# A change to a kernel

A Trainium2 kernel in Tile. Each change is traced through the code before it is run; then its result is given, and at the end why.

## The inputs

The reference program's inputs, by name, type and shape:

~~~text
x: float32 [8, 100, 512]
ctx_1024: float32 [8, 722, 512]
L0_xattn_Wq: float32 [512, 512]
L0_xattn_bq: float32 [512]
L0_xattn_Wk: float32 [512, 512]
L0_xattn_bk: float32 [512]
L0_xattn_Wv: float32 [512, 512]
L0_xattn_bv: float32 [512]
L0_xattn_Wo: float32 [512, 512]
L0_xattn_bo: float32 [512]
L0_ffn_theta: float32 [512, 512]
L0_ffn_phi: float32 [512, 512]
L0_ffn_theta_noise: float32 [512, 512]
L0_ffn_phi_noise: float32 [512, 512]
~~~

## The kernel

This version passes the check below.

~~~python
import math
from contextlib import ExitStack
import concourse.bass as bass
import concourse.tile as tile
from concourse import mybir
from concourse.bass import ds
from concourse.masks import make_identity
from concourse._compat import with_exitstack
FP = mybir.dt.float32
I32 = mybir.dt.int32
AF = mybir.ActivationFunctionType
ALU = mybir.AluOpType
AX = mybir.AxisListType
PSUM = bass.MemoryType.PSUM
B, Q, S, DM = 8, 100, 722, 512
H, HD = 16, 32
P = 128
NG = DM // P
HG = P // HD
NR = HG * Q
NFULL = NR // P
LEFT = NR - NFULL * P
NT = NG * NFULL + 1
SH = S // 2
CK = 121
NC = 6
SP = CK * NC
GT = NFULL * 2 + 1
SCALE = HD ** -0.5
EPS = 1e-5
N_NEWTON = 5
N_NEWTON_ALL = 20
RESIDUAL = 4e-6
TWO_PI = 2.0 * math.pi
INV_2PI = 1.0 / TWO_PI
C1 = 6.28125
C2 = 1.93500518798828125e-3
C3 = TWO_PI - C1 - C2
MAGIC = 1.5 * 2.0 ** 23
@with_exitstack
def xattn_ffn(
    ctx: ExitStack,
    tc: tile.TileContext,
    x: bass.AP,
    ctxT: bass.AP,
    wq: bass.AP,
    bq: bass.AP,
    wk: bass.AP,
    bk: bass.AP,
    wv: bass.AP,
    bv: bass.AP,
    wo: bass.AP,
    bo: bass.AP,
    theta: bass.AP,
    phi: bass.AP,
    theta_noise: bass.AP,
    phi_noise: bass.AP,
    out: bass.AP,
):
    nc = tc.nc
    const = ctx.enter_context(tc.tile_pool(name="const", bufs=1))
    big = ctx.enter_context(tc.tile_pool(name="big", bufs=1))
    vpool = ctx.enter_context(tc.tile_pool(name="vpool", bufs=2))
    rows = ctx.enter_context(tc.tile_pool(name="rows", bufs=1))
    work = ctx.enter_context(tc.tile_pool(name="work", bufs=2))
    small = ctx.enter_context(tc.tile_pool(name="small", bufs=4))
    ps_sc = ctx.enter_context(tc.tile_pool(name="ps_sc", bufs=2, space=PSUM))
    ps_tr = ctx.enter_context(tc.tile_pool(name="ps_tr", bufs=1, space=PSUM))
    ps_m = ctx.enter_context(tc.tile_pool(name="ps_m", bufs=2, space=PSUM))
    ident = const.tile([P, P], FP, name="ident")
    make_identity(nc, ident)
    eps_t = const.tile([P, 1], FP, name="eps_t")
    nc.vector.memset(eps_t, EPS)
    half_pi = const.tile([P, 1], FP, name="half_pi")
    nc.vector.memset(half_pi, math.pi / 2)
    zero_b = const.tile([P, 1], FP, name="zero_b")
    nc.vector.memset(zero_b, 0.0)
    seg = const.tile([P, GT, 8], FP, name="seg")
    nc.vector.memset(seg, 1.0)
    nc.vector.memset(seg[:, :, 0:1], 0.0)
    inv_j = const.tile([P, GT, 8], FP, name="inv_j")
    for j in range(8):
        nc.vector.memset(inv_j[:, :, j : j + 1], 1.0 / (j + 1))
    resid = const.tile([P, B, NT], FP, name="resid")
    def load_w(w, name):
        t = const.tile([P, NG, DM], FP, name=name)
        nc.sync.dma_start(t, w.rearrange("(c p) f -> p c f", p=P))
        return t
    def load_bias_T(b, name):
        t = const.tile([P, NG], FP, name=name)
        nc.sync.dma_start(t, b)
        return t
    def load_bias_row(b, name):
        t = const.tile([P, DM], FP, name=name)
        nc.sync.dma_start(t, b.partition_broadcast(P))
        return t
    x_tiles = {}
    def load_x(b):
        x_t = rows.tile([Q, DM], FP, name="x_t", bufs=3)
        nc.sync.dma_start(x_t, x[ds(b, 1)].rearrange("o q d -> q (o d)"))
        return x_t
    def load_ctx(b):
        c_t = big.tile([P, NG, S], FP, name="c_t")
        nc.sync.dma_start(c_t, ctxT[ds(b, 1)].rearrange("o (c p) s -> p (o c) s", p=P))
        return c_t
    x_first = load_x(0)
    wq_sb = load_w(wq, "wq_sb")
    bq_sb = load_bias_T(bq, "bq_sb")
    c_first = load_ctx(0)
    wk_sb = load_w(wk, "wk_sb")
    bk_sb = load_bias_T(bk, "bk_sb")
    wv_sb = load_w(wv, "wv_sb")
    bv_sb = load_bias_row(bv, "bv_sb")
    bo_sb = load_bias_row(bo, "bo_sb")
    cos_sb = load_w(theta, "cos_sb")
    sin_sb = load_w(phi, "sin_sb")
    wo_sb = load_w(wo, "wo_sb")
    qb = const.tile([P, NG, NR + HD - LEFT], FP, name="qb")
    nc.gpsimd.memset(qb, 0.0)
    sbuf3 = [const.tile([P, GT, SP], FP, name=f"scores{i}") for i in range(3)]
    for t in sbuf3:
        nc.gpsimd.memset(t[:, :, S:], 0.0)
    def phases(w_sb, noise, quarter, bias_t, lo, hi):
        nv = noise.rearrange("(c p) f -> p c f", p=P)
        for c in range(NG):
            a = w_sb[:, c, :]
            n_t = work.tile([P, DM], FP, name="n_t")
            nc.sync.dma_start(n_t, nv[:, c, :])
            nc.gpsimd.tensor_tensor(a, a, n_t, ALU.add)
            nc.gpsimd.tensor_scalar(n_t, a, INV_2PI, quarter, ALU.mult, ALU.add)
            nc.gpsimd.tensor_scalar(n_t, n_t, MAGIC, 1.0, ALU.add, ALU.mult)
            nc.gpsimd.tensor_scalar(n_t, n_t, -MAGIC, -1.0, ALU.add, ALU.mult)
            for part in (C1, C2, C3):
                m_t = work.tile([P, DM], FP, name="m_t", bufs=1)
                nc.gpsimd.tensor_scalar(m_t, n_t, part, 1.0, ALU.mult, ALU.mult)
                nc.gpsimd.tensor_tensor(a, a, m_t, ALU.add)
            nc.gpsimd.tensor_scalar(a, a, hi, lo, ALU.min, ALU.max)
        for c in range(NG):
            nc.scalar.activation(w_sb[:, c, :], w_sb[:, c, :], AF.Sin, bias=bias_t)
    def layernorm(x_t):
        st = small.tile([Q, 6], FP, name="st")
        nc.vector.bn_stats(st, x_t)
        mv = small.tile([Q, 2], FP, name="mv")
        nc.vector.bn_aggr(mv, st)
        sd = small.tile([Q, 1], FP, name="sd")
        nc.scalar.activation(sd, mv[:, 1:2], AF.Sqrt, bias=eps_t[:Q])
        rs = small.tile([Q, 1], FP, name="rs")
        nc.vector.reciprocal(rs, sd)
        h_t = rows.tile([Q, DM], FP, name="h_t")
        nc.vector.tensor_scalar(h_t, x_t, mv[:, 0:1], rs, ALU.subtract, ALU.mult)
        pt = ps_m.tile([P, NG, P], FP, name="pm")
        for c in range(NG):
            nc.tensor.transpose(pt[:, c, :Q], h_t[:, c * P : (c + 1) * P], ident[:Q, :Q])
        hT = work.tile([P, NG, Q], FP, name="hT", bufs=1)
        nc.scalar.copy(hT, pt[:, :, :Q])
        return hT
    def prep(b, st, load=True):
        def loads():
            if load:
                st["x"] = load_x(b)
                st["c"] = load_ctx(b)
        def queries():
            hT = layernorm(st["x"])
            nc.gpsimd.tensor_tensor(st["x"], st["x"], bo_sb[:Q], ALU.add)
            pq = ps_m.tile([P, NG, P], FP, name="pm")
            for g in range(NG):
                for c in range(NG):
                    nc.tensor.matmul(
                        pq[:, g, :Q],
                        lhsT=wq_sb[:, c, g * P : (g + 1) * P],
                        rhs=hT[:, c, :],
                        start=(c == 0),
                        stop=(c == NG - 1),
                    )
            for j in range(HG):
                r = slice(j * HD, (j + 1) * HD)
                nc.vector.tensor_tensor(
                    qb[r, :, j * Q : (j + 1) * Q],
                    pq[r, :, :Q],
                    bq_sb[r, :, None].to_broadcast([HD, NG, Q]),
                    ALU.add,
                )
        def keys(g):
            if g == 0:
                st["k"] = big.tile([P, NG, S], FP, name="k_t")
            pk = ps_sc.tile([P, 2, 512], FP, name="psc")
            for i in range(2):
                for c in range(NG):
                    nc.tensor.matmul(
                        pk[:, i, :SH],
                        lhsT=wk_sb[:, c, g * P : (g + 1) * P],
                        rhs=st["c"][:, c, i * SH : (i + 1) * SH],
                        start=(c == 0),
                        stop=(c == NG - 1),
                    )
            nc.scalar.activation(
                st["k"][:, g, :].rearrange("p (i s) -> p i s", i=2),
                pk[:, :, :SH],
                AF.Identity,
                bias=bk_sb[:, g : g + 1],
            )
        def values(c):
            if c == 0:
                st["v"] = vpool.tile([P, NC, DM], FP, name="v_t")
            n = min(CK, S - c * CK)
            pv = ps_m.tile([P, DM], FP, name="pm")
            for k in range(NG):
                nc.tensor.matmul(
                    pv[:n],
                    lhsT=st["c"][:, k, c * CK : c * CK + n],
                    rhs=wv_sb[:, k, :],
                    start=(k == 0),
                    stop=(k == NG - 1),
                )
            nc.vector.tensor_tensor(st["v"][:n, c, :], pv[:n], bv_sb[:n], ALU.add)
        pieces = [loads, queries]
        pieces += [lambda g=g: keys(g) for g in range(NG)]
        pieces += [lambda c=c: values(c) for c in range(NC)]
        return pieces
    def tiles_of(half):
        t = [(g, c) for g in (2 * half, 2 * half + 1) for c in range(NFULL)]
        return t + [(None, NFULL)] if half else t
    def fill_tile(st, gr, i):
        g, c = gr["tiles"][i]
        psc = ps_sc.tile([P, 2, 512], FP, name="psc")
        for k in range(2):
            if g is not None:
                nc.tensor.matmul(
                    psc[:, k, :SH],
                    lhsT=qb[:, g, c * P : (c + 1) * P],
                    rhs=st["k"][:, g, k * SH : (k + 1) * SH],
                    start=True,
                    stop=True,
                )
            else:
                for gg in range(NG):
                    nc.tensor.matmul(
                        psc[gg * HD : (gg + 1) * HD, k, :SH],
                        lhsT=qb[:, gg, NFULL * P : NFULL * P + HD],
                        rhs=st["k"][:, gg, k * SH : (k + 1) * SH],
                        start=True,
                        stop=True,
                    )
        top = gr["top"]
        nc.vector.max(top[:, i, :], psc[:, :, :SH])
        m_t = small.tile([P, 1], FP, name="m1")
        nc.vector.tensor_scalar(m_t, top[:, i, 0:1], SCALE, None, ALU.mult)
        nc.scalar.activation(
            gr["y"][:, i, :S].rearrange("p (k s) -> p k s", k=2),
            psc[:, :, :SH],
            AF.Identity,
            bias=m_t,
            scale=-SCALE,
        )
    def new_group(half, buf):
        return {
            "tiles": tiles_of(half),
            "y": sbuf3[buf],
            "top": small.tile([P, GT, 8], FP, name="top"),
        }
    def start_group(gr):
        n = len(gr["tiles"])
        top = gr["top"]
        y8 = small.tile([P, GT, 8], FP, name="y8")
        nc.vector.tensor_tensor(
            y8[:, :n], top[:, :n, 0:1].to_broadcast([P, n, 8]), top[:, :n], ALU.subtract
        )
        cs = small.tile([P, GT, 8], FP, name="cs")
        nc.vector.tensor_tensor_scan(
            cs[:, :n].rearrange("p t j -> p (t j)"),
            seg[:, :n].rearrange("p t j -> p (t j)"),
            y8[:, :n].rearrange("p t j -> p (t j)"),
            0.0,
            ALU.mult,
            ALU.add,
        )
        nc.vector.tensor_scalar(cs[:, :n], cs[:, :n], SCALE, 1.0, ALU.mult, ALU.add)
        nc.vector.tensor_tensor(cs[:, :n], cs[:, :n], inv_j[:, :n], ALU.mult)
        u = small.tile([P, GT], FP, name="u")
        nc.vector.tensor_reduce(u[:, :n], cs[:, :n], AX.X, ALU.min)
        gr["u"] = u
    def newton(gr):
        n = len(gr["tiles"])
        u = gr["u"]
        s_t = small.tile([P, GT], FP, name="s_t")
        n_t = small.tile([P, GT], FP, name="cnt")
        for i in range(n):
            y = gr["y"][:, i, :S]
            ja = work.tile([P, S], FP, name="ja", bufs=1)
            nc.scalar.activation(
                ja, y, AF.Relu, bias=u[:, i : i + 1], scale=-1.0, accum_out=s_t[:, i : i + 1]
            )
            jv = work.tile([P, S], FP, name="jv", bufs=1)
            nc.vector.tensor_scalar(
                jv, y, u[:, i : i + 1], None, ALU.is_lt, ALU.add, accum_out=n_t[:, i : i + 1]
            )
        r = small.tile([P, GT], FP, name="r")
        nc.vector.reciprocal(r[:, :n], n_t[:, :n])
        d = small.tile([P, GT], FP, name="d")
        nc.vector.scalar_tensor_tensor(
            d[:, :n], s_t[:, :n], -1.0, r[:, :n], ALU.add, ALU.mult
        )
        u2 = small.tile([P, GT], FP, name="u")
        nc.vector.tensor_tensor(u2[:, :n], u[:, :n], d[:, :n], ALU.subtract)
        gr["u"] = u2
    def weights_tile(gr, i, sums):
        y = gr["y"][:, i, :]
        nc.scalar.activation(
            y[:, :S],
            y[:, :S],
            AF.Relu,
            bias=gr["u"][:, i : i + 1],
            scale=-1.0,
            accum_out=sums,
        )
        ptr = ps_tr.tile([P, 2, 512], FP, name="ptr")
        for c in range(NC):
            nc.tensor.transpose(
                ptr[:CK, c // 3, (c % 3) * P : (c % 3 + 1) * P],
                y[:, c * CK : (c + 1) * CK],
                ident,
            )
        aT = work.tile([P, NC, P], FP, name="aT")
        nc.vector.tensor_copy(
            aT[:CK].rearrange("p (k c) r -> p k (c r)", k=2), ptr[:CK, :, : 3 * P]
        )
        return aT
    def values_tile(st, gr, i, aT):
        g, c = gr["tiles"][i]
        oT = st["oT"]
        def product(dst, gg, lo, n):
            for k in range(NC):
                m = min(CK, S - k * CK)
                nc.tensor.matmul(
                    dst,
                    lhsT=st["v"][:m, k, gg * P : (gg + 1) * P],
                    rhs=aT[:m, k, lo : lo + n],
                    start=(k == 0),
                    stop=(k == NC - 1),
                )
        last = HG - 1
        if g is None:
            po = ps_m.tile([P, NG, P], FP, name="pm")
            for gg in range(NG):
                product(po[:, gg, :LEFT], gg, gg * HD, LEFT)
            nc.scalar.copy(oT[last * HD :, :, Q - LEFT :], po[last * HD :, :, :LEFT])
            return
        if c == 0:
            gr["po"] = ps_m.tile([P, DM], FP, name="pm")
        po = gr["po"]
        product(po[:, c * P : (c + 1) * P], g, 0, P)
        if c == NFULL - 1:
            for j in range(HG):
                n = Q if j < last else Q - LEFT
                nc.scalar.copy(
                    oT[j * HD : (j + 1) * HD, g, :n],
                    po[j * HD : (j + 1) * HD, j * Q : j * Q + n],
                )
    def tail(b, st):
        def residual():
            py = ps_m.tile([P, DM], FP, name="pm")
            for g in range(NG):
                nc.tensor.matmul(
                    py[:Q],
                    lhsT=st["oT"][:, g, :],
                    rhs=wo_sb[:, g, :],
                    start=(g == 0),
                    stop=(g == NG - 1),
                )
            nc.vector.tensor_tensor(st["x"], py[:Q], st["x"], ALU.add)
        def norm():
            st["hT"] = layernorm(st["x"])
        def ffn():
            sq = []
            for w_sb in (cos_sb, sin_sb):
                pr = ps_m.tile([P, DM], FP, name="pm")
                for c in range(NG):
                    nc.tensor.matmul(
                        pr[:Q],
                        lhsT=st["hT"][:, c, :],
                        rhs=w_sb[:, c, :],
                        start=(c == 0),
                        stop=(c == NG - 1),
                    )
                s_t = rows.tile([Q, DM], FP, name="sq", bufs=3)
                nc.scalar.activation(s_t, pr[:Q], AF.Square)
                sq.append(s_t)
            st["sq"] = sq
        def result():
            a, s_t = st["sq"]
            nc.gpsimd.tensor_tensor(a, a, s_t, ALU.add)
            nc.scalar.activation(a, a, AF.Sqrt)
            nc.gpsimd.tensor_tensor(a, a, st["x"], ALU.add)
            nc.gpsimd.dma_start(out[ds(b, 1)].rearrange("o q d -> q (o d)"), a)
        return [residual, norm, ffn, result]
    def fill_half(st, gr, prev=None):
        n = len(gr["tiles"])
        fin = finish_steps(*prev) if prev else []
        for k in range(max(n, len(fin))):
            if k < len(fin):
                fin[k]()
            if k < n:
                fill_tile(st, gr, k)
        start_group(gr)
    def finish_steps(b, st, gr, first):
        n = len(gr["tiles"])
        hold = {}
        def step(i):
            if i < n:
                hold[i] = weights_tile(gr, i, resid[:, b, first + i : first + i + 1])
            if i > 0:
                values_tile(st, gr, i - 1, hold.pop(i - 1))
        return [lambda i=i: step(i) for i in range(n + 1)]
    nA = len(tiles_of(0))
    st = {"x": x_first, "c": c_first}
    for piece in prep(0, st, load=False):
        piece()
    grA, grB = new_group(0, 0), new_group(1, 1)
    fill_half(st, grA)
    fill_half(st, grB)
    todo = [
        lambda: phases(cos_sb, theta_noise, 0.25, half_pi, -4.7123884, 1.5707960),
        lambda: phases(sin_sb, phi_noise, 0.0, zero_b, -3.1415925, 3.1415925),
    ]
    for b in range(B):
        nxt = {}
        if b + 1 < B:
            todo += prep(b + 1, nxt)
        slots = 2 * N_NEWTON
        done = 0
        for k in range(slots):
            newton((grA, grB)[k % 2])
            want = -(-len(todo) * (k + 1) // slots)
            while done < want:
                todo[done]()
                done += 1
        st["oT"] = work.tile([P, NG, Q], FP, name="oT")
        if b + 1 < B:
            nA_, nB_ = new_group(0, (2 * b + 2) % 3), new_group(1, (2 * b + 3) % 3)
            fill_half(nxt, nA_, (b, st, grA, 0))
            fill_half(nxt, nB_, (b, st, grB, nA))
        else:
            for f in finish_steps(b, st, grA, 0) + finish_steps(b, st, grB, nA):
                f()
        todo = tail(b, st)
        if b + 1 < B:
            st, grA, grB = nxt, nA_, nB_
    for piece in todo:
        piece()
_ARGS = [
    "x", "ctx_1024", "L0_xattn_Wq", "L0_xattn_bq", "L0_xattn_Wk", "L0_xattn_bk", "L0_xattn_Wv",
    "L0_xattn_bv", "L0_xattn_Wo", "L0_xattn_bo", "L0_ffn_theta", "L0_ffn_phi",
    "L0_ffn_theta_noise", "L0_ffn_phi_noise",
]
def kernel(**inputs):
    import numpy as np
    import concourse.bacc as bacc
    from concourse.bass_utils import run_bass_kernel_spmd
    nc = bacc.Bacc("TRN2", target_bir_lowering=False, num_devices=1)
    arrays, args = {}, []
    for name in _ARGS:
        a = np.asarray(inputs[name])
        if name == "ctx_1024":
            a = a.transpose(0, 2, 1)
        elif name in ("L0_xattn_bq", "L0_xattn_bk"):
            a = a.reshape(NG, P).T
        a = np.ascontiguousarray(a)
        arrays[f"in_{name}"] = a
        args.append(
            nc.dram_tensor(f"in_{name}", a.shape, mybir.dt.from_np(a.dtype), kind="ExternalInput").ap()
        )
    args.append(nc.dram_tensor("out_0", (B, Q, DM), FP, kind="ExternalOutput").ap())
    with tile.TileContext(nc) as tc:
        xattn_ffn(tc, *args)
    r = run_bass_kernel_spmd(nc, [arrays], core_ids=[0])
    return r.results[0]["out_0"]
~~~

## The check

Each version is built for the chip and then run in the instruction-level simulator with its race detector on. The run must end, and the outputs must be finite and agree with the reference within bounds. A version can fail by a data race, a semaphore race, a deadlock, NaN or inf, wrong values, a read of memory that it has not written, or a refusal by the build. The simulator fills memory that was never written with NaN and refuses most reads of bytes that still belong to an earlier tile. Tile gives a tile its slot at its first write; tiles of one tag take their slots in the order in which the code first writes them, while other ready work may be reordered; a deadlock over slots is found when the kernel is built.

## Change 1, to the kernel above

~~~diff
--- before.py
+++ after.py
@@ -60,7 +60,7 @@
     nc = tc.nc
     const = ctx.enter_context(tc.tile_pool(name="const", bufs=1))
     big = ctx.enter_context(tc.tile_pool(name="big", bufs=1))
-    vpool = ctx.enter_context(tc.tile_pool(name="vpool", bufs=2))
+    vpool = ctx.enter_context(tc.tile_pool(name="vpool", bufs=3))
     rows = ctx.enter_context(tc.tile_pool(name="rows", bufs=1))
     work = ctx.enter_context(tc.tile_pool(name="work", bufs=2))
     small = ctx.enter_context(tc.tile_pool(name="small", bufs=4))
@@ -115,23 +115,24 @@
     cos_sb = load_w(theta, "cos_sb")
     sin_sb = load_w(phi, "sin_sb")
     wo_sb = load_w(wo, "wo_sb")
-    qb = const.tile([P, NG, NR + HD - LEFT], FP, name="qb")
-    nc.gpsimd.memset(qb, 0.0)
-    sbuf3 = [const.tile([P, GT, SP], FP, name=f"scores{i}") for i in range(3)]
-    for t in sbuf3:
+    qb = [const.tile([P, 2, NR + HD - LEFT], FP, name=f"qb{i}") for i in range(2)]
+    for t in qb:
+        nc.gpsimd.memset(t, 0.0)
+    scores = [const.tile([P, GT, SP], FP, name=f"scores{i}") for i in range(3)]
+    for t in scores:
         nc.gpsimd.memset(t[:, :, S:], 0.0)
     def phases(w_sb, noise, quarter, bias_t, lo, hi):
         nv = noise.rearrange("(c p) f -> p c f", p=P)
         for c in range(NG):
             a = w_sb[:, c, :]
-            n_t = work.tile([P, DM], FP, name="n_t")
+            n_t = rows.tile([P, DM], FP, name="n_t", tag="sq", bufs=3)
             nc.sync.dma_start(n_t, nv[:, c, :])
             nc.gpsimd.tensor_tensor(a, a, n_t, ALU.add)
             nc.gpsimd.tensor_scalar(n_t, a, INV_2PI, quarter, ALU.mult, ALU.add)
             nc.gpsimd.tensor_scalar(n_t, n_t, MAGIC, 1.0, ALU.add, ALU.mult)
             nc.gpsimd.tensor_scalar(n_t, n_t, -MAGIC, -1.0, ALU.add, ALU.mult)
             for part in (C1, C2, C3):
-                m_t = work.tile([P, DM], FP, name="m_t", bufs=1)
+                m_t = rows.tile([P, DM], FP, name="m_t", tag="sq", bufs=3)
                 nc.gpsimd.tensor_scalar(m_t, n_t, part, 1.0, ALU.mult, ALU.mult)
                 nc.gpsimd.tensor_tensor(a, a, m_t, ALU.add)
             nc.gpsimd.tensor_scalar(a, a, hi, lo, ALU.min, ALU.max)
@@ -151,75 +152,76 @@
         pt = ps_m.tile([P, NG, P], FP, name="pm")
         for c in range(NG):
             nc.tensor.transpose(pt[:, c, :Q], h_t[:, c * P : (c + 1) * P], ident[:Q, :Q])
-        hT = work.tile([P, NG, Q], FP, name="hT", bufs=1)
+        hT = work.tile([P, NG, Q], FP, name="hT")
         nc.scalar.copy(hT, pt[:, :, :Q])
         return hT
-    def prep(b, st, load=True):
-        def loads():
-            if load:
-                st["x"] = load_x(b)
-                st["c"] = load_ctx(b)
-        def queries():
-            hT = layernorm(st["x"])
-            nc.gpsimd.tensor_tensor(st["x"], st["x"], bo_sb[:Q], ALU.add)
-            pq = ps_m.tile([P, NG, P], FP, name="pm")
-            for g in range(NG):
-                for c in range(NG):
-                    nc.tensor.matmul(
-                        pq[:, g, :Q],
-                        lhsT=wq_sb[:, c, g * P : (g + 1) * P],
-                        rhs=hT[:, c, :],
-                        start=(c == 0),
-                        stop=(c == NG - 1),
-                    )
-            for j in range(HG):
-                r = slice(j * HD, (j + 1) * HD)
-                nc.vector.tensor_tensor(
-                    qb[r, :, j * Q : (j + 1) * Q],
-                    pq[r, :, :Q],
-                    bq_sb[r, :, None].to_broadcast([HD, NG, Q]),
-                    ALU.add,
-                )
-        def keys(g):
-            if g == 0:
-                st["k"] = big.tile([P, NG, S], FP, name="k_t")
-            pk = ps_sc.tile([P, 2, 512], FP, name="psc")
-            for i in range(2):
-                for c in range(NG):
-                    nc.tensor.matmul(
-                        pk[:, i, :SH],
-                        lhsT=wk_sb[:, c, g * P : (g + 1) * P],
-                        rhs=st["c"][:, c, i * SH : (i + 1) * SH],
-                        start=(c == 0),
-                        stop=(c == NG - 1),
-                    )
-            nc.scalar.activation(
-                st["k"][:, g, :].rearrange("p (i s) -> p i s", i=2),
-                pk[:, :, :SH],
-                AF.Identity,
-                bias=bk_sb[:, g : g + 1],
-            )
-        def values(c):
-            if c == 0:
-                st["v"] = vpool.tile([P, NC, DM], FP, name="v_t")
-            n = min(CK, S - c * CK)
-            pv = ps_m.tile([P, DM], FP, name="pm")
-            for k in range(NG):
+    def loads(b, st):
+        st["x"] = load_x(b)
+        st["c"] = load_ctx(b)
+    def norm(st):
+        st["hT"] = layernorm(st["x"])
+        nc.gpsimd.tensor_tensor(st["x"], st["x"], bo_sb[:Q], ALU.add)
+    def queries(st, half):
+        pq = ps_m.tile([P, NG, P], FP, name="pm")
+        for k in range(2):
+            g = 2 * half + k
+            for c in range(NG):
                 nc.tensor.matmul(
-                    pv[:n],
-                    lhsT=st["c"][:, k, c * CK : c * CK + n],
-                    rhs=wv_sb[:, k, :],
-                    start=(k == 0),
-                    stop=(k == NG - 1),
-                )
-            nc.vector.tensor_tensor(st["v"][:n, c, :], pv[:n], bv_sb[:n], ALU.add)
-        pieces = [loads, queries]
-        pieces += [lambda g=g: keys(g) for g in range(NG)]
-        pieces += [lambda c=c: values(c) for c in range(NC)]
-        return pieces
+                    pq[:, k, :Q],
+                    lhsT=wq_sb[:, c, g * P : (g + 1) * P],
+                    rhs=st["hT"][:, c, :],
+                    start=(c == 0),
+                    stop=(c == NG - 1),
+                )
+        for j in range(HG):
+            r = slice(j * HD, (j + 1) * HD)
+            nc.vector.tensor_tensor(
+                qb[half][r, :, j * Q : (j + 1) * Q],
+                pq[r, :2, :Q],
+                bq_sb[r, 2 * half : 2 * half + 2, None].to_broadcast([HD, 2, Q]),
+                ALU.add,
+            )
+    def keys(st, g):
+        if g % 2 == 0:
+            st["k", g // 2] = big.tile([P, 2, S], FP, name=f"k_t{g // 2}")
+        pk = ps_sc.tile([P, 2, 512], FP, name="psc")
+        for i in range(2):
+            for c in range(NG):
+                nc.tensor.matmul(
+                    pk[:, i, :SH],
+                    lhsT=wk_sb[:, c, g * P : (g + 1) * P],
+                    rhs=st["c"][:, c, i * SH : (i + 1) * SH],
+                    start=(c == 0),
+                    stop=(c == NG - 1),
+                )
+        nc.scalar.activation(
+            st["k", g // 2][:, g % 2, :].rearrange("p (i s) -> p i s", i=2),
+            pk[:, :, :SH],
+            AF.Identity,
+            bias=bk_sb[:, g : g + 1],
+        )
+    def values(st, c):
+        if c == 0:
+            st["v"] = vpool.tile([P, NC, DM], FP, name="v_t")
+        n = min(CK, S - c * CK)
+        pv = ps_m.tile([P, DM], FP, name="pm")
+        for k in range(NG):
+            nc.tensor.matmul(
+                pv[:n],
+                lhsT=st["c"][:, k, c * CK : c * CK + n],
+                rhs=wv_sb[:, k, :],
+                start=(k == 0),
+                stop=(k == NG - 1),
+            )
+        nc.vector.tensor_tensor(st["v"][:n, c, :], pv[:n], bv_sb[:n], ALU.add)
+    def prep(b, st, half):
+        ks = [lambda g=g: keys(st, g) for g in (2 * half, 2 * half + 1)]
+        if half == 0:
+            return [lambda: norm(st), lambda: queries(st, 0), *ks]
+        return [lambda: queries(st, 1), *ks] + [lambda c=c: values(st, c) for c in range(NC)]
     def tiles_of(half):
         t = [(g, c) for g in (2 * half, 2 * half + 1) for c in range(NFULL)]
-        return t + [(None, NFULL)] if half else t
+        return [(None, NFULL), *t] if half else t
     def fill_tile(st, gr, i):
         g, c = gr["tiles"][i]
         psc = ps_sc.tile([P, 2, 512], FP, name="psc")
@@ -227,8 +229,8 @@
             if g is not None:
                 nc.tensor.matmul(
                     psc[:, k, :SH],
-                    lhsT=qb[:, g, c * P : (c + 1) * P],
-                    rhs=st["k"][:, g, k * SH : (k + 1) * SH],
+                    lhsT=qb[g // 2][:, g % 2, c * P : (c + 1) * P],
+                    rhs=st["k", g // 2][:, g % 2, k * SH : (k + 1) * SH],
                     start=True,
                     stop=True,
                 )
@@ -236,8 +238,8 @@
                 for gg in range(NG):
                     nc.tensor.matmul(
                         psc[gg * HD : (gg + 1) * HD, k, :SH],
-                        lhsT=qb[:, gg, NFULL * P : NFULL * P + HD],
-                        rhs=st["k"][:, gg, k * SH : (k + 1) * SH],
+                        lhsT=qb[gg // 2][:, gg % 2, NFULL * P :],
+                        rhs=st["k", gg // 2][:, gg % 2, k * SH : (k + 1) * SH],
                         start=True,
                         stop=True,
                     )
@@ -255,7 +257,7 @@
     def new_group(half, buf):
         return {
             "tiles": tiles_of(half),
-            "y": sbuf3[buf],
+            "y": scores[buf],
             "top": small.tile([P, GT, 8], FP, name="top"),
         }
     def start_group(gr):
@@ -281,28 +283,29 @@
         gr["u"] = u
     def newton(gr):
         n = len(gr["tiles"])
-        u = gr["u"]
         s_t = small.tile([P, GT], FP, name="s_t")
-        n_t = small.tile([P, GT], FP, name="cnt")
-        for i in range(n):
-            y = gr["y"][:, i, :S]
+        n_t = small.tile([P, GT], FP, name="n_t")
+        def sums(i):
+            y, u = gr["y"][:, i, :S], gr["u"][:, i : i + 1]
             ja = work.tile([P, S], FP, name="ja", bufs=1)
             nc.scalar.activation(
-                ja, y, AF.Relu, bias=u[:, i : i + 1], scale=-1.0, accum_out=s_t[:, i : i + 1]
+                ja, y, AF.Relu, bias=u, scale=-1.0, accum_out=s_t[:, i : i + 1]
             )
             jv = work.tile([P, S], FP, name="jv", bufs=1)
             nc.vector.tensor_scalar(
-                jv, y, u[:, i : i + 1], None, ALU.is_lt, ALU.add, accum_out=n_t[:, i : i + 1]
-            )
-        r = small.tile([P, GT], FP, name="r")
-        nc.vector.reciprocal(r[:, :n], n_t[:, :n])
-        d = small.tile([P, GT], FP, name="d")
-        nc.vector.scalar_tensor_tensor(
-            d[:, :n], s_t[:, :n], -1.0, r[:, :n], ALU.add, ALU.mult
-        )
-        u2 = small.tile([P, GT], FP, name="u")
-        nc.vector.tensor_tensor(u2[:, :n], u[:, :n], d[:, :n], ALU.subtract)
-        gr["u"] = u2
+                jv, y, u, None, ALU.is_lt, ALU.add, accum_out=n_t[:, i : i + 1]
+            )
+        def update():
+            r = small.tile([P, GT], FP, name="r")
+            nc.vector.reciprocal(r[:, :n], n_t[:, :n])
+            d = small.tile([P, GT], FP, name="d")
+            nc.vector.scalar_tensor_tensor(
+                d[:, :n], s_t[:, :n], -1.0, r[:, :n], ALU.add, ALU.mult
+            )
+            u = small.tile([P, GT], FP, name="u")
+            nc.vector.tensor_tensor(u[:, :n], gr["u"][:, :n], d[:, :n], ALU.subtract)
+            gr["u"] = u
+        return [lambda i=i: sums(i) for i in range(n)] + [update]
     def weights_tile(gr, i, sums):
         y = gr["y"][:, i, :]
         nc.scalar.activation(
@@ -368,21 +371,20 @@
                     stop=(g == NG - 1),
                 )
             nc.vector.tensor_tensor(st["x"], py[:Q], st["x"], ALU.add)
-        def norm():
-            st["hT"] = layernorm(st["x"])
         def ffn():
+            hT = layernorm(st["x"])
             sq = []
             for w_sb in (cos_sb, sin_sb):
                 pr = ps_m.tile([P, DM], FP, name="pm")
                 for c in range(NG):
                     nc.tensor.matmul(
                         pr[:Q],
-                        lhsT=st["hT"][:, c, :],
+                        lhsT=hT[:, c, :],
                         rhs=w_sb[:, c, :],
                         start=(c == 0),
                         stop=(c == NG - 1),
                     )
-                s_t = rows.tile([Q, DM], FP, name="sq", bufs=3)
+                s_t = rows.tile([Q, DM], FP, name="s_t", tag="sq", bufs=3)
                 nc.scalar.activation(s_t, pr[:Q], AF.Square)
                 sq.append(s_t)
             st["sq"] = sq
@@ -392,60 +394,73 @@
             nc.scalar.activation(a, a, AF.Sqrt)
             nc.gpsimd.tensor_tensor(a, a, st["x"], ALU.add)
             nc.gpsimd.dma_start(out[ds(b, 1)].rearrange("o q d -> q (o d)"), a)
-        return [residual, norm, ffn, result]
-    def fill_half(st, gr, prev=None):
+        return [residual, ffn, result]
+    def fill(st, gr):
         n = len(gr["tiles"])
-        fin = finish_steps(*prev) if prev else []
-        for k in range(max(n, len(fin))):
-            if k < len(fin):
-                fin[k]()
-            if k < n:
-                fill_tile(st, gr, k)
-        start_group(gr)
-    def finish_steps(b, st, gr, first):
+        return [lambda i=i: fill_tile(st, gr, i) for i in range(n)] + [lambda: start_group(gr)]
+    def finish(st, gr, sums):
         n = len(gr["tiles"])
-        hold = {}
-        def step(i):
+        held = {}
+        def piece(i):
+            if "oT" not in st:
+                st["oT"] = work.tile([P, NG, Q], FP, name="oT")
             if i < n:
-                hold[i] = weights_tile(gr, i, resid[:, b, first + i : first + i + 1])
+                held[i] = weights_tile(gr, i, sums(i))
             if i > 0:
-                values_tile(st, gr, i - 1, hold.pop(i - 1))
-        return [lambda i=i: step(i) for i in range(n + 1)]
-    nA = len(tiles_of(0))
-    st = {"x": x_first, "c": c_first}
-    for piece in prep(0, st, load=False):
-        piece()
-    grA, grB = new_group(0, 0), new_group(1, 1)
-    fill_half(st, grA)
-    fill_half(st, grB)
-    todo = [
-        lambda: phases(cos_sb, theta_noise, 0.25, half_pi, -4.7123884, 1.5707960),
-        lambda: phases(sin_sb, phi_noise, 0.0, zero_b, -3.1415925, 3.1415925),
-    ]
-    for b in range(B):
-        nxt = {}
+                values_tile(st, gr, i - 1, held.pop(i - 1))
+        return [lambda i=i: piece(i) for i in range(n + 1)]
+    def run(*lists):
+        at = [((i + 0.5) / len(l), n, i) for n, l in enumerate(lists) for i in range(len(l))]
+        for _, n, i in sorted(at):
+            lists[n][i]()
+    NH = 2 * B
+    sts = [{} for _ in range(B)]
+    sts[0] = {"x": x_first, "c": c_first}
+    groups = {}
+    FIRST = 2
+    def updates(s, lo, hi):
+        if s not in groups:
+            return []
+        gr, made = groups[s], {}
+        def piece(k, i):
+            if i == 0:
+                made[k] = newton(gr)
+            made[k][i]()
+        n = len(gr["tiles"]) + 1
+        return [[lambda k=k, i=i: piece(k, i) for i in range(n)] for k in range(lo, hi)]
+    def filling(s):
+        if s >= NH:
+            return []
+        groups[s] = new_group(s % 2, s % 3)
+        return fill(sts[s // 2], groups[s])
+    def finishing(s):
+        if s not in groups:
+            return []
+        b, h = divmod(s, 2)
+        at = h * len(tiles_of(0))
+        return finish(sts[b], groups[s], lambda i: resid[:, b, at + i : at + i + 1])
+    run(prep(0, sts[0], 0) + prep(0, sts[0], 1))
+    run(filling(0))
+    for s in range(NH + 2):
+        b, h = divmod(s, 2)
+        pieces = []
+        if s == 0:
+            pieces += [
+                lambda: phases(cos_sb, theta_noise, 0.25, half_pi, -4.7123884, 1.5707960),
+                lambda: phases(sin_sb, phi_noise, 0.0, zero_b, -3.1415925, 3.1415925),
+            ]
+        if h == 0 and b >= 2:
+            pieces += tail(b - 2, sts[b - 2])
         if b + 1 < B:
-            todo += prep(b + 1, nxt)
-        slots = 2 * N_NEWTON
-        done = 0
-        for k in range(slots):
-            newton((grA, grB)[k % 2])
-            want = -(-len(todo) * (k + 1) // slots)
-            while done < want:
-                todo[done]()
-                done += 1
-        st["oT"] = work.tile([P, NG, Q], FP, name="oT")
-        if b + 1 < B:
-            nA_, nB_ = new_group(0, (2 * b + 2) % 3), new_group(1, (2 * b + 3) % 3)
-            fill_half(nxt, nA_, (b, st, grA, 0))
-            fill_half(nxt, nB_, (b, st, grB, nA))
-        else:
-            for f in finish_steps(b, st, grA, 0) + finish_steps(b, st, grB, nA):
-                f()
-        todo = tail(b, st)
-        if b + 1 < B:
-            st, grA, grB = nxt, nA_, nB_
-    for piece in todo:
+            if h == 0:
+                loads(b + 1, sts[b + 1])
+            pieces += prep(b + 1, sts[b + 1], h)
+        old, new = updates(s - 1, FIRST, N_NEWTON), updates(s, 0, FIRST)
+        turns = []
+        while old or new:
+            turns += (old.pop(0) if len(old) > len(new) else new.pop(0))
+        run(finishing(s - 2), filling(s + 1), turns, pieces)
+    for piece in tail(B - 1, sts[B - 1]):
         piece()
 _ARGS = [
     "x", "ctx_1024", "L0_xattn_Wq", "L0_xattn_bq", "L0_xattn_Wk", "L0_xattn_bk", "L0_xattn_Wv",
~~~

### Trace

1. The hunks, in order.
 - `vpool` goes from `bufs=2` to `bufs=3` (tag `v_t`).
 - `qb` becomes two tiles `qb0`/`qb1`, and `sbuf3` is renamed `scores`.
 - `n_t` and `m_t` of `phases` move from `work` to `rows` tag `sq`, 3 slots, shared with `s_t`.
 - `hT` goes from one slot to two.
 - `prep` is split into `loads`, `norm`, `queries(half)`, `keys` and `values`; `k_t` becomes `k_t0` and `k_t1`.
 - The `(None, NFULL)` tile moves to the front of half 1.
 - `newton` becomes a list of pieces, `norm` folds into `ffn`, `fill_half` becomes the list `fill`, and `finish_steps` is renamed `finish`.
 - `run` merges lists by fractional position. The main loop runs over half-groups `s` on buffers `s % 3`.

2. Constants: NG=4, HG=4, NR=400, NFULL=3, LEFT=16, NT=13, GT=7, SP=726. Half 0 has 6 tiles, half 1 has 7.

3. Is `qb[0]` overwritten before the leftover tile reads it? Group 2b+1 fills at step 2b, where `queries(st, 0)` for batch b+1 also runs. The leftover tile is fill piece 0 of 8, at 0.0625. At s=2 the pieces list has 4 entries, so `norm` sits at 0.125 and `queries` at 0.375. At s=0 `queries` is piece 3 of 6, at 0.583; with the tail it is piece 4 of 7, at 0.643. The read precedes the write in every case, and `k_t0` is rewritten later still. Closed by the leading `(None, NFULL)`.

4. `k_t1` of batch b is read at step 2b and replaced at 2b+1. `c_t` of batch b is last read by `values` at step 2b-1, or in the opening `run` for b=0, and is reloaded by `loads(b + 1, ...)` at step 2b. Both orders hold.

5. Does `x_t` with three slots deadlock? At s=4, `loads(3, ...)` is written before `tail(0)`, while x of batches 0, 1 and 2 are live. The load waits for the last read in `result` of batch 0. Those tail pieces need `oT` of batch 0, finished at steps 2 and 3, and nothing from x of batch 3; `norm` of batch 3 follows them in the list. There is no cycle.

6. Tag `sq`: one `n_t` and three `m_t` per trip need at most three slots, and each `m_t` is read before a reuse. The tail first takes this tag at s=4. `oT` has at most two live tiles. `v_t` has three: at step 2b+3, batches b, b+1 and b+2 are live, and three slots cover them. In tag `pm`, `po` holds one slot while the other serves short uses, each drained within its piece. PSUM stays 4+2+2 = 8 banks.

7. Operands: `pq[r, :2, :Q]` and `bq_sb[r, 2*half:2*half+2, None]` both give [32, 2, 100]. `qb[gg // 2][:, gg % 2, NFULL * P :]` is 416-384 = 32 columns. The leftover columns 400 to 415 come from the memset. All written before use.

8. Does the added space fit? Growth is 12288 (`v_t`) + 1600 (`hT`) - 6144 (two `n_t`, one `m_t`) = 7744 bytes per partition, so the full total is needed.
 - `const`: six weights 49152; scores 3 x 7 x 726 x 4 = 60984; `qb` 2 x 3328 = 6656; `bv`, `bo` 4096; `ident` 512; `seg` and `inv_j` 448; `resid` 416; the rest 44. Sum 122308.
 - `big`: `c_t` 4 x 722 x 4 = 11552, `k_t0` and `k_t1` 5776 each. Sum 23104.
 - `vpool`: 3 x 12288 = 36864.
 - `rows`: `x_t` 6144, `h_t` 2048, `sq` 6144. Sum 14336.
 - `work`: `hT` 3200, `oT` 3200, `ja` 2888, `jv` 2888, `aT` 2 x 3072 = 6144. Sum 18320.
 - `small`: four slots of 24+8+4+4+4, three of 224, five of 28, i.e. 856. Sum 3424.
 The total is 218356 bytes before any padding.

9. The Trainium skill, on its SBUF page, gives 224 KiB active per partition and about 208 KiB usable after the 16 KiB descriptor scratch, i.e. 212992 bytes. The total exceeds that by 5364 bytes. The version before the change totals 210612, which fits with 2380 to spare, so the sum agrees with a kernel that builds. Sharing `sq` recovers 6144 of the 13888 bytes added, which is not enough. Padding can only widen the gap. The pools are all entered in `ctx` and stay open to the end, so no two can overlap. The allocation does not fit.

10. Is a scores buffer refilled too early? `finishing(s - 2)` uses buffer (s-2)%3, and `filling(s + 1)` uses (s+1)%3, the same buffer. At s=2, group 0 finishes in 6+1 = 7 pieces, while group 3 fills in 7+1 = 8. `(i + 0.5) / len(l)` puts fill 0 at 0.0625 and finish 0 at 0.0714. So `fill_tile` writes `scores[0][:, 0, :S]` before `weights_tile` reads it, and this repeats for every i, at each even s from 2 to 14. At odd s the lengths swap and the order is right.

11. Tile orders these accesses as the code writes them, so this is no race. The old `u` is applied to another group's `y`, and the Relu result then lands in the new group's scores. The values are finite but wrong for half 0 of batches 0 to 6, if the kernel ever runs.

12. Weighing: step 10 is certain on every schedule but needs a run. Step 8 comes earlier, at allocation, and rests on the usable size of 208 KiB. Should the builder allow the full 224 KiB, wrong values would be the result instead. The forecast is a build refusal for lack of SBUF space, with wrong values as the second fault behind it.

Verdict before the run: the build refuses it (chance of passing: 3 in 100).

### Result

The version was refused by the build.

~~~text
ValueError: Not enough space for pool "work" with 17.9375 kb per partition, max_allocated=0 in MemoryType.SB. There was 15.625 kb per partition left
  Pool allocated at kernel.py:65
  line 489, in kernel: xattn_ffn(tc, *args)
~~~

## Trying a fix

Steps 8 and 9 found it: `work` asks 17.9375 kb (18368 bytes with 32-byte padding), only 15.625 kb remain, and `small` still needs 3968 bytes. A repair must free 6336 bytes. The order fault of step 10 is mended too: `finish` must reach each scores slot before `fill`.

~~~diff
--- before.py
+++ after.py
@@ -148,5 +148,5 @@
         rs = small.tile([Q, 1], FP, name="rs")
         nc.vector.reciprocal(rs, sd)
-        h_t = rows.tile([Q, DM], FP, name="h_t")
+        h_t = rows.tile([Q, DM], FP, name="h_t", tag="sq", bufs=3)
         nc.vector.tensor_scalar(h_t, x_t, mv[:, 0:1], rs, ALU.subtract, ALU.mult)
         pt = ps_m.tile([P, NG, P], FP, name="pm")
@@ -288,9 +288,9 @@
         def sums(i):
             y, u = gr["y"][:, i, :S], gr["u"][:, i : i + 1]
-            ja = work.tile([P, S], FP, name="ja", bufs=1)
+            ja = work.tile([P, S], FP, name="ja", tag="junk", bufs=1)
             nc.scalar.activation(
                 ja, y, AF.Relu, bias=u, scale=-1.0, accum_out=s_t[:, i : i + 1]
             )
-            jv = work.tile([P, S], FP, name="jv", bufs=1)
+            jv = work.tile([P, S], FP, name="jv", tag="junk", bufs=1)
             nc.vector.tensor_scalar(
                 jv, y, u, None, ALU.is_lt, ALU.add, accum_out=n_t[:, i : i + 1]
@@ -398,5 +398,9 @@
     def fill(st, gr):
         n = len(gr["tiles"])
-        return [lambda i=i: fill_tile(st, gr, i) for i in range(n)] + [lambda: start_group(gr)]
+        def piece(i):
+            fill_tile(st, gr, i)
+            if i == n - 1:
+                start_group(gr)
+        return [lambda i=i: piece(i) for i in range(n)]
     def finish(st, gr, sums):
         n = len(gr["tiles"])
@@ -404,5 +408,5 @@
         def piece(i):
             if "oT" not in st:
-                st["oT"] = work.tile([P, NG, Q], FP, name="oT")
+                st["oT"] = work.tile([P, NG, Q], FP, name="oT", bufs=1)
             if i < n:
                 held[i] = weights_tile(gr, i, sums(i))
~~~

Sharing frees 2048 (`h_t`), 2912 (`ja`, `jv`) and 1600 (`oT`) bytes, 6560 in all, 224 above the need. `residual` reads the old `oT` before the first copy into the next. At even `s`, finish and fill both have 7 pieces, and ties go to finish; at odd `s` finish leads with 8 against 6. The narrow space margin and the slot waits, `x_t` at s=4 included, are the remaining risk. A pass is likely. Chance of passing: 84 in 100.

The patched version passed the check.

The pass confirms that the pools fit and that the patched order gives right values; it was not run on a chip. The patch cures both faults. It gives up the second `oT` slot, the overlap of `ja` with `jv` in one junk slot, and the separate slot of `h_t`. No run tested a hunk alone, the `fill` hunk included. `hT` at `bufs=1` could free 1600 bytes in place of `oT`.

## Why change 1 failed

The build places a pool only if the space left holds it; the message gives this rule. Every pool is entered in `ctx` and stays open, so `small`, entered after `work`, must fit too. Before the change, `bufs=2` in `vpool` and `bufs=1` on `hT` kept the sum inside the limit.

The second fault has its own rule: Tile orders a write and another access to the same bytes as the code writes them, so `run` must place each read of the old scores before the refill. In the first kernel the buffer filled in a `fill_half` call was never the one that this call's `fin[k]()` read: `nB_` took the buffer of `grA`, finished in the call before, and `nA_` took that of the previous batch's `grB`.

On a chip. The build refuses this version, so no program exists and nothing reaches a chip.

The trace in hindsight. The trace's forecast was right. Steps 8 and 9 decided it. Rounded to 32 bytes, the first four pools, 196612 in step 8, become 196832; with the 16000 left that makes 212832, which is 160 below the 212992 of step 9. The printed lines do not explain those 160 bytes.

Step 11 names too little: the Relu results that land in the new group's scores would also spoil half 1 of batches 1 to 7.

The second fault of steps 10 and 11 holds on recount, but the failing version never ran, so no run showed its wrong values. In the patched version `finish` and `fill` have equal lengths at even `s` from 2 to 14, and the list given first to `run` wins each tie. Its pass also bears out steps 5 and 6: `x_t` and `sq` did not deadlock, the latter with `h_t` added to its three slots.

To carry over. When a change raises `bufs` on a large tile in a nearly full SBUF, add up every open pool in bytes, with each tile rounded up to 32, and compare growth with what sharing a tag gives back. When two merged lists touch one buffer, compare the position of each read with that of the refill, for every pair of lengths, ties included.
